# A change to a kernel

A Trainium2 kernel in raw Bass. Each change is traced through the code before it is run; then its result is given, and at the end why.

## The inputs

From the reference program:

~~~python
kernel_name = 'mk_conv_preact_d2_conv_nchw64_r2_44e20b'
~~~

The reference program's inputs, by name, type and shape:

~~~text
x: float32 [2, 32, 48, 48]
L0_conv_W1: float32 [16, 32]
L0_conv_b1: float32 [16]
L0_conv_a1: float32 [1]
L0_conv_W2: float32 [16, 32]
L0_conv_b2: float32 [16]
L0_conv_a2: float32 [1]
L0_conv_Wa: float32 [32, 32]
L0_conv_ba: float32 [32]
L0_conv_aa: float32 [1]
L0_conv_Wd: float32 [32, 32, 3, 3]
L0_conv_bd: float32 [32]
~~~

## The kernel

This version passes the check below. Parts that the changes do not touch are left out, as marked.

~~~python
from contextlib import ExitStack
import concourse.bass as bass
import concourse.mybir as mybir
import numpy as np
F32 = mybir.dt.float32
F32R = mybir.dt.float32r
ALU = mybir.AluOpType
ACT = mybir.ActivationFunctionType
AX = mybir.AxisListType
B, C, H, W = 2, 32, 48, 48
CR = C // 2
Q = H * W
HL, WL = H // 2, W // 2
L = HL * WL
HALF = L // 2
ROWS = 8
CHUNK = ROWS * W
NCH = Q // CHUNK
QUARTER = Q // 4
REFQ = L // 4
GN_EPS = 1e-5
NORM_EPS = 1e-4
SOFTMAX_SCALE = 10.0
TPC = 3
JW = W // TPC
NT = B * NCH * TPC
NG = B * NCH
LAG = 3
FILL = TPC * LAG
KP = WL + 1
PT = (HL + 2) * KP + 2
KROWS = 5
KB = 5
KEYS = [KROWS * KP] * 4 + [(HL - 4 * KROWS) * KP]
ZT = [1, 2, 3, 4, 5, 0]
P0, P1, P2, P3, P4, P5, PAIR0, Z1 = (0, 3), 6, 9, 12, 15, 18, (21, 24), 27
NTILES = 30
SLOT = [None, P1, P2, P3, P4, P5]
SUMS = {"pair0": 0, "z1": 3, "pair2": 6, "z2": 7, "z3": 12, "pair4": 15, "z4": 16}
SUMS_EVERY = {"pair0": 1, "z1": 1, "pair2": 2, "z2": 2, "z3": 1, "pair4": 2, "z4": 2}
NSUMS = 21
NTILE_EDGES = 3
NPOOL_EDGES = NTILE_EDGES
SUMS_FOR = [6, 12, 15, 21, 21, 21]
GP = W + 2
P_W1, P_W2, P_WA, P_WD = 0, 96, 192, 288
P_B1, P_B2, P_BA, P_A1, P_A2, P_AA, P_BD = 576, 577, 578, 579, 580, 581, 582
NP = 584
F_W1, F_WA, NF = 0, 96, 96 + 4 * C
HALFQ = Q // 2
BLOCKS = NCH + 2
SHIFTS = [(0, 3), (-1, 3), (1, 2)]
IM2COL = len(SHIFTS) + 3
EMPTIES = {"mean": "dve", "bias_2": "dve", "bias_1": "dve", "bias_a": "dve", "conv2": "dve", "conv1": "dve", "emb": "dve", "ek": "dve", "norm": "dve", "inorm": "dve", "zn": "act", "d1": "dve",
           "d2": "dve"}
BEFORE = [
# ... lines 57 to 59 left out
SPREAD = [
# ... lines 61 to 67 left out
SPLIT_LEAD = 10
def stages(b, *names):
    return [(name, b, i) for name, n in names for i in range(n)]
def side_jobs():
    before = [(name, 0, k) for name, parts in BEFORE for k in parts]
# ... lines 73 to 80 left out
def sums_done(b, name, jb):
    return NSUMS * b + SUMS[name] + SUMS_EVERY[name] * jb + 1
def program(nc, x, params, dct, x1_copy, out):
    before, gaps, behind = side_jobs()
# ... lines 85 to 91 left out
    def emptied(n):
        eng = EMPTIES[plan[n][0]]
        return eng, sum(EMPTIES[name] == eng for name, _, _ in plan[:n + 1])
    with ExitStack() as ctx:
        def sb(name, shape, dt=F32):
            return ctx.enter_context(nc.sbuf_tensor(name, shape, dt))
        def pb(name, shape):
            return ctx.enter_context(nc.psum_tensor(name, shape, F32))
        def sem(name):
            return ctx.enter_context(nc.semaphore(name))
        def sems(name, n=B):
            return [sem(f"{name}{i}") for i in range(n)]
        ident = sb("ident", [128, 128])
# ... lines 105 to 120 left out
        sign = sb("sign", [128, 3])
# ... lines 122 to 129 left out
        nt = sb("nt", [128, NTILES, PT])
        yh = sb("yh", [128, KB, CHUNK], F32R)
        yl = sb("yl", [128, KB, CHUNK], F32R)
        kh = [sb(f"kh{b}", [128, KB, 128], F32R) for b in range(B)]
        kl = [sb(f"kl{b}", [128, KB, 128], F32R) for b in range(B)]
        wdf = sb("wdf", [128, 128])
        wdh = sb("wdh", [128, 128], F32R)
        wdl = sb("wdl", [128, 128], F32R)
        th = sb("th", [128, CHUNK], F32R)
        tl = sb("tl", [128, CHUNK], F32R)
        vim = sb("vim", [128, Q])
        v2 = sb("v2", [128, Q])
        mh = sb("mh", [128, 2, CHUNK], F32R)
# ... lines 143 to 153 left out
        with ExitStack() as over:
            def tmp(name, shape, dt=F32):
                return over.enter_context(nc.sbuf_tensor(name, shape, dt))
# ... lines 157 to 172 left out
        res = [sb(f"res{b}", [2 * H, C // 2 * W]) for b in range(B)]
        ps = pb("ps", [128, 2, 512])
        zt = pb("zt", [128, 2, 512])
        yt = pb("yt", [128, 512])
        pd = pb("pd", [128, 512])
        pm = pb("pm", [128, 2, 512])
        s_par = sem("params_in")
        s_wdin = sem("output_weights_in")
# ... lines 181 to 189 left out
        s_tiles = sem("tile_edges_zeroed")
# ... lines 191 to 207 left out
        s_sign = sem("slope_signs")
        s_zero = sem("operands_zeroed")
        s_khi = sem("embed_high")
        s_wd = sem("output_weights_split")
        s_var = sems("variance")
        s_root = sems("inverse_root")
        s_x2 = sems("ref_x")
# ... lines 215 to 232 left out
        s_pn = sem("softmax")
        s_add = sem("row_sums")
        s_zt = sem("sums_turned")
        s_yh = sem("sums_high")
        s_yl = sem("sums_low")
        s_mb = sem("values_block_done")
        s_th = sem("values_high")
        s_tl = sem("values_low")
        s_wdm = sem("output_taps_done")
        s_fin = sem("x1_chunk")
        s_var2 = sems("variance2")
        s_root2 = sems("inverse_root2")
# ... lines 245 to 249 left out
        def F(ap):
            return ap.bitcast(F32)
        def bank(n):
            if n < nbefore:
                return (pm[:, 0, :], pm[:, 1, :], yt[:, :], pd[:, :])[n % 4]
            return pm[:, n % 2, :]
        def wait_emptied(eng, name, b, i):
            who, count = emptied(misc_no[name, b, i])
            eng.wait_ge(s_free[who], count)
        def group(eng, name, b, i):
            n = misc_no[name, b, i]
            eng.wait_ge(s_mf, n + 1)
            return bank(n)
        def strided(ap, start, *dims):
            return bass.AP(ap.tensor, ap.offset + start, [list(ap.ap[0])] + [list(d) for d in dims])
        def place_free(eng):
            eng.wait_ge(s_mf, misc_no["ek", B - 1, 1] + 1)
            for t in range(NCH):
                eng.wait_ge(s_mim[t], 16 * IM2COL * B)
            eng.wait_ge(s_wim[B - 1], 16 * IM2COL)
        def perform(jobs, handlers):
            for name, b, i in jobs:
                if name in handlers:
                    handlers[name](b, i)
        def x1(b):
            return v2[64 + C * b:64 + C * (b + 1), :]
        def scores_of(t):
            return zt if t < FILL and t % 2 else ps
        def tile_of(g, jb):
            b, t = g // NCH, g % NCH
            return (SLOT[t] if t else P0[b]) + jb
        def keys_at(tile, row, n, shift=0):
            at = (row + 1) * KP + 1 + shift
            return nt[:, tile, at:at + n]
        def chunk_rows(src, t, col=0, width=W):
            return strided(src, W * t + col, (W * NCH, ROWS), (1, width))
        def by_column_group(chunk):
            return strided(chunk, 0, (JW, ROWS), (JW * ROWS, TPC), (1, JW))
        def in_column_groups(src, t):
            return strided(src, CHUNK * t, (W, ROWS), (JW, TPC), (1, JW))
        def turned(bank, rows, dh=0, col=0, width=W):
            return strided(bank[0:rows, :], GP * (1 + dh) + 1 + col, (GP, ROWS), (1, width))
        @block.sync
        def _(sp):
            def load_x(b, quarters):
                src = x[b].rearrange("c h w -> c (h w)")
                if b:
                    sp.wait_ge(s_mf, misc_no["conv1", b - 1, ROWS - 1] + 1)
                for r in quarters:
                    sp.dma_start(x4[b][C * r:C * (r + 1), :],
                                 src[:, QUARTER * r:QUARTER * (r + 1)]).then_inc(s_x4[b], 16)
            def load_copies(b):
                if b:
                    sp.wait_ge(s_xl[b - 1], 2)
                for k in range(3):
                    sp.dma_start(x3f[C * k:C * (k + 1), :],
                                 x[b].rearrange("c h w -> c (h w)")).then_inc(s_x3[b], 16)
# ... lines 307 to 319 left out
            def ref_patches(b):
                sp.wait_ge(s_const, 6)
                sp.wait_ge(s_wimg[b], 1)
                if b:
                    sp.wait_ge(s_w[b - 1], 2)
                im2col(wimg, 1, WL, L, wim, wim8, slice(0, L), s_wim[b])
            def match_patches(b):
                sp.wait_ge(s_const, 6)
                sp.wait_ge(s_mimg[b], 1)
                for t in range(NCH):
                    if b:
                        sp.wait_ge(s_split, NCH * (b - 1) + t + 1)
                    im2col(mimg, 1 + CHUNK * t, CHUNK, CHUNK, vim, v2 if b or t else None, slice(CHUNK * t, CHUNK * (t + 1)), s_mim[t])
            def output_weights():
                sp.wait_ge(s_wdin, 1)
                for u in range(2):
                    for v in range(2):
                        for si in range(u + 1):
                            for sj in range(v + 1):
                                tap = 3 * (0 if si else u + 1) + (0 if sj else v + 1)
                                k, n = C * (2 * u + v), C * (2 * si + sj)
                                sp.dma_start(wdf[k:k + C, n:n + C],
                                             params[0:C, P_WD + C * tap:P_WD + C * (tap + 1)]).then_inc(s_wdin, 16)
            load_x(0, range(2))
            output_weights()
            load_copies(0)
            for b in range(B):
                sp.dma_start(x1(b), x[b].rearrange("c h w -> c (h w)")).then_inc(s_xin[b], 16)
            sp.dma_start(cosm[:, :], dct).then_inc(s_cos, 16)
            ref_patches(0)
            load_x(1, range(4))
            match_patches(0)
            load_copies(1)
            ref_patches(1)
            match_patches(1)
            for b in range(B):
                sp.wait_ge(s_fin, 4 * NCH * (b + 1))
                sp.dma_start(x1_copy[b], x1(b)).then_inc(s_x1out[b], 16)
                sp.wait_ge(s_x1out[b], 16)
                place_free(sp)
                pairs = x1_copy[b].rearrange("(p t) (h w) -> t h p w", t=2, w=W)
                for t in range(2):
                    dst = xr[b][H * t:H * (t + 1), :].rearrange("h (p w) -> h p w", w=W)
                    sp.dma_start(dst, pairs[t]).then_inc(s_xr[b], 16)
            for b in range(B):
                for i in range(2):
                    wait_emptied(sp, "d2", b, i)
                    dst = out[b].rearrange("(g p t) k l -> g t k p l", g=2, t=2)
                    for t in range(2):
# ... lines 369 to 372 left out
        def _(pool):
            chain = [0]
            def link(ins):
                chain[0] += 1
                ins.then_inc(pool_chain, 1)
                pool.wait_ge(pool_chain, chain[0])
# ... lines 379 to 387 left out
            def zeros():
                pool.memset(wdf[:, :], 0.0).then_inc(s_wdin, 1)
# ... lines 390 to 400 left out
            def inverse_root(m, half, var_ready, ready):
                pool.wait_ge(var_ready, 1)
                pool.tensor_tensor(m[:, 3:4], m[:, 1:2], half, ALU.pow).then_inc(ready, 1)
                pool.wait_ge(ready, 1)
            def mean(b, _):
                inverse_root(gm[b][:, :], mhalf[:, :], s_var[b], s_root[b])
            def squares(b, _):
# ... lines 408 to 412 left out
                src = wimg[32:64, 0:n]
                pool.tensor_tensor(sq[32:64, 1:1 + n], src, src, ALU.mult).then_inc(s_sqp[b], 1)
                pool.wait_ge(s_sqp[b], 1)
                pool.wait_ge(s_sq[b], 2)
# ... lines 417 to 419 left out
            def output_weights():
                pool.wait_ge(s_wdin, 1 + 16 * 9)
                pool.wait_ge(s_sign, 1)
                link(pool.tensor_tensor(wdf[:, :], wdf[:, :], sign[:, 2:3].to_broadcast([128, 128]), ALU.mult))
                link(pool.tensor_copy(wdh[:, :], wdf[:, :]))
                pool.tensor_tensor(wdl[:, :], wdf[:, :], F(wdh[:, :]), ALU.subtract).then_inc(s_wd, 1)
            def inverse_norms(b, _):
                wait_emptied(pool, "norm", b, 0)
                pool.tensor_tensor(nrm[:, 6:12], nrm[:, 0:6], mhalf[0:96, 0:1].to_broadcast([96, 6]),
                                   ALU.pow).then_inc(s_inv[b], 1)
                pool.wait_ge(s_inv[b], 1)
            def query_low(b, i):
# ... lines 432 to 437 left out
                low = by_column_group(mr[32:48, k, :])
                pool.tensor_tensor(low, in_column_groups(v2[32:48, :], i), F(low), ALU.subtract).then_inc(s_split, 1)
                pool.wait_ge(s_split, g + 1)
            def total(b, name, jb, dst, to, one, row1, other, row2, rows):
                n = KP * rows - 1
                pool.tensor_tensor(nt[:, dst, (to + 1) * KP + 1:(to + 1) * KP + 1 + n],
                                   nt[:, one, (row1 + 1) * KP + 1:(row1 + 1) * KP + 1 + n],
                                   nt[:, other, (row2 + 1) * KP + 1:(row2 + 1) * KP + 1 + n],
                                   ALU.add).then_inc(s_add, 1)
                pool.wait_ge(s_add, sums_done(b, name, jb))
            def row_sums(g, jb):
                b, t = g // NCH, g % NCH
                if t == 0:
                    return
                pool.wait_ge(s_pn, TPC * g + jb + 1)
                if t == 1:
                    total(b, "pair0", jb, PAIR0[b] + jb, -1, P0[b] + jb, -1, P1 + jb, 0, HL + 1)
                elif t == 2:
                    if b:
                        pool.wait_ge(s_zt, KB * (NCH * (b - 1) + 1))
                    total(b, "z1", jb, Z1 + jb, 0, PAIR0[b] + jb, -1, P2 + jb, 1, HL)
                elif t == 3:
                    if b and jb == 0:
                        pool.wait_ge(s_zt, KB * (NCH * (b - 1) + 5))
                        pool.memset(nt[:, P1:P5, 0:KP], 0.0).then_inc(s_edge, 1)
                        pool.wait_ge(s_edge, b)
                    total(b, "pair2", jb, P2 + jb, -1, P2 + jb, -1, P3 + jb, 0, HL + 1)
                    total(b, "z2", jb, P1 + jb, -1, P2 + jb, 0, P1 + jb, -1, HL)
                elif t == 4:
                    total(b, "z3", jb, P2 + jb, -1, P2 + jb, -1, P4 + jb, 1, HL)
                elif t == 5:
                    total(b, "pair4", jb, P4 + jb, -1, P4 + jb, -1, P5 + jb, 0, HL + 1)
                    total(b, "z4", jb, P3 + jb, -1, P4 + jb, 0, P3 + jb, -1, HL)
            def deviation(b, i):
                rows = slice(64 + C * b, 64 + C * (b + 1))
                inverse_root(mv2[rows, :], mhalf[rows, :], s_var2[b], s_root2[b])
# ... lines 474 to 477 left out
            output_weights()
            pool.wait_ge(s_wd, 1)
            for s in range(steps):
                if s < NT:
                    row_sums(s // TPC, s % TPC)
                for n in range(3):
                    perform(gaps.get((s, n), []), handlers)
            perform(behind, handlers)
        @block.tensor
        def _(pe):
            def misc(name, b, i):
                n = misc_no[name, b, i]
                if n < nbefore:
                    if n >= 4:
                        wait_emptied(pe, *plan[n - 4])
                else:
                    wait_emptied(pe, *plan[max(n - 2, nbefore - 1)])
                return bank(n)
            def mean(b, _):
                pe.wait_ge(s_stat[b], 1)
                if b == 0:
                    pe.wait_ge(s_comb, 1)
                o = misc("mean", b, 0)
                nc.tensor.matmul(o[:, 0:2], comb[:, :, :].rearrange("p q c -> p (q c)"), mv[:, :], start=True,
                                 stop=True).then_inc(s_mf, 1)
            def bias_2(b, _):
                pe.wait_ge(s_wb2[b], 1)
                o = misc("bias_2", b, 0)
                nc.tensor.matmul(o[0:96, 0:1], wb2[:, 0, :], gm[b][:, 2:3], start=True, stop=True).then_inc(s_mf, 1)
            def bias_1(b, _):
                if b == 0:
                    pe.wait_ge(s_wb1, 1)
                else:
                    pe.wait_ge(s_wsf[b], 2)
                o = misc("bias_1", b, 0)
                w = wb1[0:C, 0, :] if b == 0 else wsf[0:C, F_W1:F_W1 + 96]
                nc.tensor.matmul(o[0:96, 0:1], w, gm[b][0:C, 0:1], start=True, stop=True).then_inc(s_mf, 1)
            def bias_a(b, _):
                pe.wait_ge(s_wsf[b], 1)
                o = misc("bias_a", b, 0)
                nc.tensor.matmul(o[:, 0:1], wsf[0:C, F_WA:F_WA + 4 * C], gm[b][0:C, 0:1], start=True,
                                 stop=True).then_inc(s_mf, 1)
# ... lines 520 to 550 left out
                last.then_inc(s_mf, 1)
            def embed_turned(b, i):
                wait_emptied(pe, "emb", b, 1)
                o = misc("ek", b, i)
                for k, blk in enumerate(range(4) if i == 0 else range(4, 5)):
                    n, at = KEYS[blk], KROWS * KP * blk
                    last = nc.tensor.transpose(o[0:n, 128 * k:128 * (k + 1)], emb[:, at:at + n], ident[:, :])
                last.then_inc(s_mf, 1)
            def norm(b, _):
                pe.wait_ge(s_sv[b], 1)
                pe.wait_ge(s_const, 2)
                o = misc("norm", b, 0)
                for n in range(6):
                    last = nc.tensor.matmul(o[0:96, n:n + 1], sv[:, 96 * n:96 * (n + 1)], ones[0:96, 0:1], start=True,
                                            stop=True)
                last.then_inc(s_mf, 1)
            def inverse_norms(b, i):
                pe.wait_ge(s_inv[b], 1)
                o = misc("inorm", b, i)
                for n in range(3):
                    last = nc.tensor.matmul(o[:, 96 * n:96 * (n + 1)],
                                            nrm[:, 6 + 3 * i + n:7 + 3 * i + n].to_broadcast([96, 128]), ident[0:96, 0:96],
                                            start=True, stop=True)
                last.then_inc(s_mf, 1)
# ... lines 575 to 589 left out
            def turn(k, blk):
                b, i = k // NCH, k % NCH
                n, r = KEYS[blk], KROWS * blk
                m = KB * k + blk
                if blk == 0:
                    pe.wait_ge(s_add, NSUMS * b + SUMS_FOR[i])
                if m >= 2:
                    pe.wait_ge(s_yl, m - 1)
                else:
                    pe.wait_ge(s_ex, FILL)
                sources = ([(Z1, 0, 0)], [(P1, -1, 0)], [(P2, -1, 0)], [(P3, -1, 0)],
                           [(P4, -1, 0), (P0[b], 1, -1)], [(PAIR0[b], 0, 0), (P5, -1, 1)])[i]
                work = [(place + jb, dr, dh, JW * jb + dj, -dj) for place, dr, dh in sources
                        for jb in range(TPC) for dj in (0, -1, 1)]
                for at, (tile, dr, dh, col, shift) in enumerate(work):
                    last = nc.tensor.matmul(turned(zt[:, m % 2, :], n, dh, col, JW), keys_at(tile, r + dr, n, shift),
                                            ident[:, :], start=at == 0, stop=at == len(work) - 1, is_transpose=True,
                                            skip_group_check=True)
                last.then_inc(s_zt, 1)
            def values(k, blk):
                b, n = k // NCH, KEYS[blk]
                pe.wait_ge(s_yl, KB * k + blk + 1)
                if blk == 0:
                    if k % NCH == 0:
                        wait_emptied(pe, "ek", b, 1)
                    if k:
                        pe.wait_ge(s_tl, k)
                for at, (e, y) in enumerate(((kh, yh), (kh, yl), (kl, yh))):
                    last = nc.tensor.matmul(yt[:, 0:CHUNK], e[b][0:n, blk, :], y[0:n, blk, :],
                                            start=blk == 0 and at == 0, stop=blk == KB - 1 and at == 2)
                last.then_inc(s_mb, 1)
            def taps(k):
                pe.wait_ge(s_tl, k + 1)
                if k == 0:
                    pe.wait_ge(s_wd, 1)
                else:
                    pe.wait_ge(s_fin, 4 * k)
                for at, (d, y) in enumerate(((wdh, th), (wdh, tl), (wdl, th))):
                    last = nc.tensor.matmul(pd[:, 0:CHUNK], d[:, :], y[:, :], start=at == 0, stop=at == 2)
                last.then_inc(s_wdm, 1)
            def x1_turned(b, i):
                part = slice(64 + C * b, 64 + C * (b + 1))
                pe.wait_ge(s_xd[b], i + 1)
                o = misc("zn", b, i)
                for k in range(16):
                    at = W * (16 * i + k)
                    last = nc.tensor.transpose(o[0:W, C * k:C * (k + 1)], xd[part, at:at + W], ident[part, part])
                last.then_inc(s_mf, 1)
# ... lines 638 to 646 left out
            def cosine_h(b, i):
                pe.wait_ge(s_cosl, 1)
                wait_emptied(pe, "d1", b, i)
                o = misc("d2", b, i)
                cols = slice(CHUNK * i, CHUNK * (i + 1))
                for n, (lhs, rhs) in enumerate(((cosh, d1h), (cosh, d1l), (cosl, d1h))):
                    last = nc.tensor.matmul(o[0:2 * H, 0:CHUNK], lhs[:, :], rhs[:, cols], start=n == 0, stop=n == 2)
                last.then_inc(s_mf, 1)
# ... lines 655 to 659 left out
            for s in range(steps):
# ... lines 661 to 669 left out
                if k >= 0 and j == 0:
                    turn(k, 1)
                if k >= 0 and j == 1:
                    if k:
                        taps(k - 1)
                    values(k, 0)
                    turn(k, 2)
                if k >= 0 and j == 2:
# ... lines 678 to 683 left out
                if k >= 0 and j == 2:
                    values(k, 3)
            values(NG - 1, 4)
            taps(NG - 1)
            perform(behind, handlers)
        @block.scalar
        def _(act):
            def zeros():
                act.wait_ge(s_const, 2)
                def zero(dst, done):
                    shape = list(dst.shape)
                    one = strided(ones[0:shape[0], :], 0, *[(0, n) for n in shape[1:]])
                    nc.scalar.activation(dst, one, ACT.Copy, scale=0.0).then_inc(done, 1)
                zero(nt[:, :, 0:KP], s_tiles)
                zero(nt[:, :, PT - KP - 2:], s_tiles)
                zero(strided(nt[:, 0, :], KP, (PT, NTILES), (KP, HL)), s_tiles)
                zero(mr[:, :, :], s_zero)
                for b in range(B):
                    zero(wr[b][:, :], s_zero)
            def x3_high(b, i):
                act.wait_ge(s_x3[b], 48)
                if b:
                    act.wait_ge(s_mf, misc_no["emb", b - 1, 1] + 1)
                cols = slice(HALFQ * i, HALFQ * (i + 1))
                nc.scalar.activation(x3[:, cols], x3f[:, cols], ACT.Copy).then_inc(s_xh[b], 1)
            def ninth_taps(b, _):
                act.wait_ge(s_const, 6)
                act.wait_ge(s_mimg[b], 1)
                at = 1 + 2 * CHUNK + SHIFTS[2][0]
                for n in range(3):
                    nc.scalar.dma_start(v2[CR * n:CR * (n + 1), 0:CHUNK],
                                        mimg[64:64 + CR, at:at + CHUNK]).then_inc(s_mim[0], 16)
            def residual(b, _):
                act.wait_ge(s_xin[b], 16)
                act.wait_ge(s_bd6, 1)
                part = slice(64 + C * b, 64 + C * (b + 1))
                nc.scalar.activation(v2[part, :], v2[part, :], ACT.Identity, bias=bd6[part, 0:1]).then_inc(s_xres[b], 1)
# ... lines 721 to 729 left out
            def embed_high(b, i):
                o = group(act, "ek", b, i)
                n, first, blocks = (KEYS[0], 0, 4) if i == 0 else (KEYS[4], 4, 1)
                nc.scalar.activation(kh[b][0:n, first:first + blocks, :],
                                     o[0:n, 0:128 * blocks].rearrange("p (k c) -> p k c", c=128),
                                     ACT.Copy).then_inc(s_khi, 1)
# ... lines 736 to 747 left out
            def squares(b, _):
                act.wait_ge(s_const, 6)
                act.wait_ge(s_wimg[b], 1)
                if b:
                    act.wait_ge(s_sv[b - 1], 1)
                n = L + 2 * WL
                nc.scalar.activation(sq[0:32, 1:1 + n], wimg[0:32, 1:1 + n], ACT.Square).then_inc(s_sq[b], 1)
                nc.scalar.activation(sq[64:96, 1:1 + n], wimg[64:96, 2:2 + n], ACT.Square).then_inc(s_sq[b], 1)
            def keys_high(b, i):
                if b == 0:
                    act.wait_ge(s_zero, 3)
                cols = slice(HALF * i, HALF * (i + 1))
                act.wait_ge(s_wsc[b], i + 1)
                nc.scalar.activation(wh[b][:, cols], wim[:, cols], ACT.Copy).then_inc(s_whi[b], 1)
                wait_emptied(act, "inorm", b, i)
                nc.scalar.activation(wr[b][0:48, cols], wim8[0:48, cols], ACT.Copy).then_inc(s_whi[b], 1)
            def exp(t):
                g, jb = t // TPC, t % TPC
                act.wait_ge(s_mx, t + 1)
                if t == 0:
                    act.wait_ge(s_tiles, NTILE_EDGES)
                if g > NCH:
                    act.wait_ge(s_zt, KB * (g - NCH + 1))
                nc.scalar.activation(strided(nt[:, tile_of(g, jb), :], KP + 1, (KP * HL // 2, 2), (KP, HL // 2), (1, WL)),
                                     strided(scores_of(t)[:, 0, :], 0, (512, 2), (WL, HL // 2), (1, WL)), ACT.Exp,
                                     bias=negm[:, t % 2:t % 2 + 1], accum_out=psm[:, t % 2:t % 2 + 1]).then_inc(s_ex, 1)
            def softmax(t):
                k = t % 2
                act.wait_ge(s_rec, t + 1)
                tile = nt[:, tile_of(t // TPC, t % TPC), KP + 1:KP + KP * HL]
                nc.scalar.activation(tile, tile, ACT.Copy, scale=rps[:, k:k + 1]).then_inc(s_pn, 1)
            def sums_high(k, blk):
                n, m = KEYS[blk], KB * k + blk
                act.wait_ge(s_zt, m + 1)
                if k:
                    act.wait_ge(s_mb, m - KB + 1)
                nc.scalar.activation(yh[0:n, blk, :].rearrange("p (h j) -> p h j", j=W), turned(zt[:, m % 2, :], n),
                                     ACT.Copy).then_inc(s_yh, 1)
            def values_high(k):
                act.wait_ge(s_mb, KB * (k + 1))
                if k:
                    act.wait_ge(s_wdm, k)
                nc.scalar.activation(th[:, :], yt[:, 0:CHUNK], ACT.Copy).then_inc(s_th, 1)
            def x1_turned(b, i):
                if i == 0:
                    if b:
                        act.wait_ge(s_mf, misc_no["d1", b - 1, 1] + 1)
                    else:
                        place_free(act)
                o = group(act, "zn", b, i)
                nc.scalar.activation(zn[:, :, 16 * i:16 * (i + 1)], o[0:W, 0:512].rearrange("w (h c) -> w c h", c=C),
                                     ACT.Copy).then_inc(s_free["act"], 1)
            def cosine_w(b, i):
                if b and i == 0:
                    act.wait_ge(s_mf, misc_no["d2", b - 1, 1] + 1)
                o = group(act, "d1", b, i)
                nc.scalar.activation(d1h[:, CHUNK * i:CHUNK * (i + 1)], o[0:2 * H, 0:CHUNK], ACT.Copy).then_inc(s_d1h, 1)
# ... lines 805 to 820 left out
            for s in range(steps):
# ... lines 822 to 828 left out
                perform(gaps.get((s, 0), []), handlers)
                if k >= 0 and j == 0:
                    sums_high(k, 0)
                    if k:
                        values_high(k - 1)
                if k >= 0 and j == 1:
                    sums_high(k, 2)
                perform(gaps.get((s, 1), []), handlers)
                if s + 1 < NT:
                    softmax(s + 1)
                if k >= 0 and j == 2:
                    sums_high(k, 4)
                perform(gaps.get((s, 2), []), handlers)
            values_high(NG - 1)
            perform(behind, handlers)
        @block.vector
        def _(dve):
            chain = [0]
            def link(ins):
                chain[0] += 1
                ins.then_inc(dve_chain, 1)
                dve.wait_ge(dve_chain, chain[0])
            def row_statistics(src, rows, stats, chunks):
                for i in chunks:
                    link(nc.vector.bn_stats(stats[rows, i, :], src[:, CHUNK * i:CHUNK * (i + 1)]))
            def variance(rows, stats, m, var_ready):
                link(nc.vector.bn_aggr(m[rows, 0:2], stats[rows, :, :]))
                nc.vector.tensor_scalar_add(m[rows, 1:2], m[rows, 1:2], GN_EPS).then_inc(var_ready, 1)
# ... lines 857 to 865 left out
            def mean(b, _):
                o = group(dve, "mean", b, 0)
                link(nc.vector.tensor_copy(gm[b][:, 0:1], o[:, 0:1]))
                link(nc.vector.scalar_tensor_tensor(out=gm[b][:, 2:3], in0=gm[b][:, 0:1], scalar=gm[b][:, 0:1],
                                                    in1=o[:, 1:2], op0=ALU.mult, op1=ALU.subtract))
                nc.vector.tensor_scalar(gm[b][:, 1:2], gm[b][:, 2:3], -1.0, GN_EPS, ALU.mult, ALU.add).then_inc(s_var[b], 1)
                dve.wait_ge(s_var[b], 1)
                nc.vector.tensor_scalar_mul(gm[b][:, 2:3], o[:, 0:1], 4.0).then_inc(s_free["dve"], 1)
            def x3_low(b, i):
                dve.wait_ge(s_xh[b], i + 1)
                part, cols = slice(C, 2 * C), slice(HALFQ * i, HALFQ * (i + 1))
                nc.vector.tensor_tensor(x3[part, cols], x3f[part, cols], F(x3[part, cols]),
                                        ALU.subtract).then_inc(s_xl[b], 1)
            def constants():
                dve.wait_ge(s_const, 1)
                quarters = strided(ident[:, :], 0, (1, C), (C, 4))
                link(nc.vector.tensor_reduce(comb1[:, :], quarters, AX.X, ALU.add))
                nc.vector.tensor_scalar_mul(comb[:, :, :], strided(comb1[:, :], 0, (0, 4), (1, C)), 0.25).then_inc(s_comb, 1)
                link(nc.vector.tensor_reduce(mask[:, :], ident[:, :].rearrange("p (q c) -> p q c", c=C), AX.X, ALU.add))
                link(nc.vector.memset(F(wsta[:, :]), 0.0))
                link(nc.vector.memset(emb[:, :], 0.0))
# ... lines 887 to 932 left out
            def biases(name, b, rows, col):
                o = group(dve, name, b, 0)
                link(nc.vector.scalar_tensor_tensor(out=bias[0:rows, col:col + 1], in0=par[0:rows, P_B1 + col:P_B1 + col + 1],
                                                    scalar=sign[0:rows, col:col + 1], in1=o[0:rows, 0:1], op0=ALU.mult,
                                                    op1=ALU.subtract))
                nc.vector.tensor_tensor(sbias[0:rows, col:col + 1], bias[0:rows, col:col + 1],
                                        par[0:rows, P_A1 + col:P_A1 + col + 1], ALU.mult).then_inc(s_free["dve"], 1)
            def edges(image, row, rows, ready):
                link(nc.vector.memset(strided(image[32:64, :], row, (row, rows)), 0.0))
                nc.vector.memset(strided(image[64:96, :], 1, (row, rows)), 0.0).then_inc(ready, 1)
# ... lines 943 to 978 left out
            def embed(b, i):
                if b and i == 0:
                    dve.wait_ge(s_mf, misc_no["ek", b - 1, 1] + 1)
                prelu("emb", b, i, 128, 2, strided(emb[:, :], HL // 2 * KP * i, (KP, HL // 2), (1, WL)))
# ... lines 983 to 990 left out
            def norms(b, _):
                o = group(dve, "norm", b, 0)
                nc.vector.tensor_scalar_max(nrm[:, 0:6], o[0:96, 0:6], NORM_EPS ** 2).then_inc(s_free["dve"], 1)
# ... lines 994 to 1009 left out
            def maximum(t):
                dve.wait_ge(s_sc, t + 1)
                nc.vector.tensor_reduce(negm[:, t % 2:t % 2 + 1], scores_of(t)[:, :, 0:HALF], AX.XY, ALU.max,
                                        negate=True).then_inc(s_mx, 1)
            def inverse_sum(t):
                k = t % 2
                dve.wait_ge(s_ex, t + 1)
                nc.vector.reciprocal(rps[:, k:k + 1], psm[:, k:k + 1]).then_inc(s_rec, 1)
            def sums_low(k, blk):
                n, m = KEYS[blk], KB * k + blk
                dve.wait_ge(s_yh, m + 1)
                if k:
                    dve.wait_ge(s_mb, m - KB + 1)
                nc.vector.tensor_tensor(yl[0:n, blk, :].rearrange("p (h j) -> p h j", j=W), turned(zt[:, m % 2, :], n),
                                        F(yh[0:n, blk, :]).rearrange("p (h j) -> p h j", j=W),
                                        ALU.subtract).then_inc(s_yl, 1)
            def values_low(k):
                dve.wait_ge(s_th, k + 1)
                if k:
                    dve.wait_ge(s_wdm, k)
                nc.vector.tensor_tensor(tl[:, :], yt[:, 0:CHUNK], F(th[:, :]), ALU.subtract).then_inc(s_tl, 1)
            def finish(k, n):
                b, t = k // NCH, ZT[k % NCH]
                if n == 0:
                    dve.wait_ge(s_wdm, k + 1)
                    if k % NCH == 0:
                        dve.wait_ge(s_xres[b], 1)
                si, sj = n // 2, n % 2
                rows = ROWS - 1 if si and t == NCH - 1 else ROWS
                cols = W - sj
                image = strided(x1(b), W * (t + si) + sj, (W * NCH, rows), (1, cols))
                tap = strided(pd[C * n:C * (n + 1), :], 0, (W, rows), (1, cols))
                nc.vector.scalar_tensor_tensor(out=image, in0=tap, scalar=1.0 / 6.0, in1=image, op0=ALU.mult,
                                               op1=ALU.add).then_inc(s_fin, 1)
                dve.wait_ge(s_fin, 4 * k + n + 1)
            def x1_rows(b):
                return slice(64 + C * b, 64 + C * (b + 1))
            def x1_statistics(b, i):
                row_statistics(x1(b), x1_rows(b), bnst2, (i,))
            def x1_deviation(b, _):
                variance(x1_rows(b), bnst2, mv2, s_var2[b])
# ... lines 1051 to 1060 left out
            def cosine_w_low(b, i):
                o = group(dve, "d1", b, i)
                dve.wait_ge(s_d1h, 2 * b + i + 1)
                cols = slice(CHUNK * i, CHUNK * (i + 1))
                nc.vector.tensor_tensor(d1l[:, cols], o[0:2 * H, 0:CHUNK], F(d1h[:, cols]),
                                        ALU.subtract).then_inc(s_free["dve"], 1)
            def cosine_split(b, _):
                if b == 0:
                    dve.wait_ge(s_cos, 16)
                    link(nc.vector.tensor_copy(cosh[:, :], cosm[:, :]))
                    nc.vector.tensor_tensor(cosl[:, :], cosm[:, :], F(cosh[:, :]), ALU.subtract).then_inc(s_cosl, 1)
            def result(b, i):
                if i == 0:
                    dve.wait_ge(s_xr[b], 16 * 2)
                o = group(dve, "d2", b, i)
                cols = slice(CHUNK * i, CHUNK * (i + 1))
                nc.vector.tensor_tensor(res[b][:, cols], o[0:2 * H, 0:CHUNK], xr[b][:, cols],
                                        ALU.add).then_inc(s_free["dve"], 1)
# ... lines 1079 to 1091 left out
            for s in range(steps):
# ... lines 1093 to 1105 left out
                    inverse_sum(s + 1)
                if k >= 0 and j == 0:
                    sums_low(k, 0)
                    if k:
                        values_low(k - 1)
                perform(gaps.get((s, 1), []), handlers)
                if k >= 0 and j == 1:
                    sums_low(k, 2)
# ... lines 1114 to 1117 left out
                        finish(k - 1, 3)
                    sums_low(k, 4)
                perform(gaps.get((s, 2), []), handlers)
            values_low(NG - 1)
            for n in range(4):
                finish(NG - 1, n)
            perform(behind, handlers)
def kernel(**inputs):
# ... lines 1126 to 1132 left out
        rows = slice(32 * r, 32 * (r + 1))
# ... lines 1134 to 1148 left out
    ins = [nc.dram_tensor(n, v.shape, F32, kind="ExternalInput").ap() for n, v in arrays.items()]
    out = nc.dram_tensor("out", (B, C, H, W), F32, kind="ExternalOutput").ap()
    x1_copy = nc.dram_tensor("x1_copy", (B, C, H * W), F32, kind="Internal").ap()
# ... lines 1152 to 1154 left out
~~~

## The check

Each version is built for the chip and then run in the instruction-level simulator with its race detector on. The run must end, and the outputs must be finite and agree with the reference within bounds. A version can fail by a data race, a semaphore race, a deadlock, NaN or inf, wrong values, a read of memory that it has not written, or a refusal by the build. The simulator fills memory that was never written with NaN and refuses most reads of bytes that still belong to an earlier tile.

## Change 1, to the kernel above

~~~diff
--- before.py
+++ after.py
@@ -33,15 +33,16 @@
 KB = 5
 KEYS = [KROWS * KP] * 4 + [(HL - 4 * KROWS) * KP]
 ZT = [1, 2, 3, 4, 5, 0]
-P0, P1, P2, P3, P4, P5, PAIR0, Z1 = (0, 3), 6, 9, 12, 15, 18, (21, 24), 27
+P0, P1, P2, P3, P4, P5, PAIR0 = 0, 3, 6, 9, 12, 15, (18, 21)
+DOWN0, UP5 = 24, 27
 NTILES = 30
-SLOT = [None, P1, P2, P3, P4, P5]
-SUMS = {"pair0": 0, "z1": 3, "pair2": 6, "z2": 7, "z3": 12, "pair4": 15, "z4": 16}
-SUMS_EVERY = {"pair0": 1, "z1": 1, "pair2": 2, "z2": 2, "z3": 1, "pair4": 2, "z4": 2}
-NSUMS = 21
-NTILE_EDGES = 3
+SLOT = [P0, P1, P2, P3, P4, P5]
+SUMS = {"pair0": 0, "z1": 3, "pair2": 6, "z2": 7, "z3": 12, "pair4": 15, "z4": 16, "z5": 21, "z0": 24}
+SUMS_EVERY = {"pair0": 1, "z1": 1, "pair2": 2, "z2": 2, "z3": 1, "pair4": 2, "z4": 2, "z5": 1, "z0": 1}
+NSUMS = 27
+NTILE_EDGES = 4
 NPOOL_EDGES = NTILE_EDGES
-SUMS_FOR = [6, 12, 15, 21, 21, 21]
+SUMS_FOR = [6, 12, 15, 21, 24, 27]
 GP = W + 2
 P_W1, P_W2, P_WA, P_WD = 0, 96, 192, 288
 P_B1, P_B2, P_BA, P_A1, P_A2, P_AA, P_BD = 576, 577, 578, 579, 580, 581, 582
@@ -133,10 +134,6 @@
         kh = [sb(f"kh{b}", [128, KB, 128], F32R) for b in range(B)]
         kl = [sb(f"kl{b}", [128, KB, 128], F32R) for b in range(B)]
         wdf = sb("wdf", [128, 128])
-        wdh = sb("wdh", [128, 128], F32R)
-        wdl = sb("wdl", [128, 128], F32R)
-        th = sb("th", [128, CHUNK], F32R)
-        tl = sb("tl", [128, CHUNK], F32R)
         vim = sb("vim", [128, Q])
         v2 = sb("v2", [128, Q])
         mh = sb("mh", [128, 2, CHUNK], F32R)
@@ -173,8 +170,7 @@
         res = [sb(f"res{b}", [2 * H, C // 2 * W]) for b in range(B)]
         ps = pb("ps", [128, 2, 512])
         zt = pb("zt", [128, 2, 512])
-        yt = pb("yt", [128, 512])
-        pd = pb("pd", [128, 512])
+        yt = pb("yt", [128, 2, 512])
         pm = pb("pm", [128, 2, 512])
         s_par = sem("params_in")
         s_wdin = sem("output_weights_in")
@@ -208,7 +204,9 @@
         s_sign = sem("slope_signs")
         s_zero = sem("operands_zeroed")
         s_khi = sem("embed_high")
-        s_wd = sem("output_weights_split")
+        s_wd = sem("output_weights_signed")
+        s_down0 = sems("row_after_shifted_in", TPC)
+        s_up5 = sems("row_before_shifted_in", TPC)
         s_var = sems("variance")
         s_root = sems("inverse_root")
         s_x2 = sems("ref_x")
@@ -235,10 +233,7 @@
         s_zt = sem("sums_turned")
         s_yh = sem("sums_high")
         s_yl = sem("sums_low")
-        s_mb = sem("values_block_done")
-        s_th = sem("values_high")
-        s_tl = sem("values_low")
-        s_wdm = sem("output_taps_done")
+        s_mb = sem("taps_block_done")
         s_fin = sem("x1_chunk")
         s_var2 = sems("variance2")
         s_root2 = sems("inverse_root2")
@@ -251,7 +246,7 @@
             return ap.bitcast(F32)
         def bank(n):
             if n < nbefore:
-                return (pm[:, 0, :], pm[:, 1, :], yt[:, :], pd[:, :])[n % 4]
+                return (pm[:, 0, :], pm[:, 1, :], yt[:, 0, :], yt[:, 1, :])[n % 4]
             return pm[:, n % 2, :]
         def wait_emptied(eng, name, b, i):
             who, count = emptied(misc_no[name, b, i])
@@ -276,8 +271,8 @@
         def scores_of(t):
             return zt if t < FILL and t % 2 else ps
         def tile_of(g, jb):
-            b, t = g // NCH, g % NCH
-            return (SLOT[t] if t else P0[b]) + jb
+            t = g % NCH
+            return SLOT[t] + jb
         def keys_at(tile, row, n, shift=0):
             at = (row + 1) * KP + 1 + shift
             return nt[:, tile, at:at + n]
@@ -287,8 +282,8 @@
             return strided(chunk, 0, (JW, ROWS), (JW * ROWS, TPC), (1, JW))
         def in_column_groups(src, t):
             return strided(src, CHUNK * t, (W, ROWS), (JW, TPC), (1, JW))
-        def turned(bank, rows, dh=0, col=0, width=W):
-            return strided(bank[0:rows, :], GP * (1 + dh) + 1 + col, (GP, ROWS), (1, width))
+        def turned(bank, rows, col=0, width=W):
+            return strided(bank[0:rows, :], 1 + col, (GP, ROWS), (1, width))
         @block.sync
         def _(sp):
             def load_x(b, quarters):
@@ -340,6 +335,18 @@
                                 k, n = C * (2 * u + v), C * (2 * si + sj)
                                 sp.dma_start(wdf[k:k + C, n:n + C],
                                              params[0:C, P_WD + C * tap:P_WD + C * (tap + 1)]).then_inc(s_wdin, 16)
+            def row_after(b):
+                for jb in range(TPC):
+                    sp.wait_ge(s_pn, TPC * NCH * b + jb + 1)
+                    if b:
+                        sp.wait_ge(s_add, sums_done(b - 1, "z5", jb))
+                    sp.dma_start(nt[0:128 - JW, DOWN0 + jb, :], nt[JW:128, P0 + jb, :]).then_inc(s_down0[jb], 16)
+            def row_before(b):
+                for jb in range(TPC):
+                    sp.wait_ge(s_pn, TPC * (NCH * (b + 1) - 1) + jb + 1)
+                    if b:
+                        sp.wait_ge(s_add, sums_done(b - 1, "z0", jb))
+                    sp.dma_start(nt[JW:128, UP5 + jb, :], nt[0:128 - JW, P5 + jb, :]).then_inc(s_up5[jb], 16)
             load_x(0, range(2))
             output_weights()
             load_copies(0)
@@ -349,10 +356,16 @@
             ref_patches(0)
             load_x(1, range(4))
             match_patches(0)
+            sp.wait_ge(s_tiles, NTILE_EDGES)
+            row_after(0)
             load_copies(1)
             ref_patches(1)
             match_patches(1)
+            row_before(0)
+            row_after(1)
             for b in range(B):
+                if b:
+                    row_before(b)
                 sp.wait_ge(s_fin, 4 * NCH * (b + 1))
                 sp.dma_start(x1_copy[b], x1(b)).then_inc(s_x1out[b], 16)
                 sp.wait_ge(s_x1out[b], 16)
@@ -420,9 +433,7 @@
             def output_weights():
                 pool.wait_ge(s_wdin, 1 + 16 * 9)
                 pool.wait_ge(s_sign, 1)
-                link(pool.tensor_tensor(wdf[:, :], wdf[:, :], sign[:, 2:3].to_broadcast([128, 128]), ALU.mult))
-                link(pool.tensor_copy(wdh[:, :], wdf[:, :]))
-                pool.tensor_tensor(wdl[:, :], wdf[:, :], F(wdh[:, :]), ALU.subtract).then_inc(s_wd, 1)
+                pool.tensor_tensor(wdf[:, :], wdf[:, :], sign[:, 2:3].to_broadcast([128, 128]), ALU.mult).then_inc(s_wd, 1)
             def inverse_norms(b, _):
                 wait_emptied(pool, "norm", b, 0)
                 pool.tensor_tensor(nrm[:, 6:12], nrm[:, 0:6], mhalf[0:96, 0:1].to_broadcast([96, 6]),
@@ -445,17 +456,24 @@
                                    nt[:, other, (row2 + 1) * KP + 1:(row2 + 1) * KP + 1 + n],
                                    ALU.add).then_inc(s_add, 1)
                 pool.wait_ge(s_add, sums_done(b, name, jb))
+            def wrapped_sums(b, jb):
+                for n in (2 * jb, 2 * jb + 1):
+                    name, at = ("z5", "z0")[n // TPC], n % TPC
+                    if name == "z5":
+                        total(b, "z5", at, P4 + at, -1, P4 + at, -1, DOWN0 + at, 1, HL)
+                    else:
+                        pool.wait_ge(s_up5[at], 16 * (b + 1))
+                        total(b, "z0", at, PAIR0[b] + at, 0, PAIR0[b] + at, 0, UP5 + at, -1, HL)
             def row_sums(g, jb):
                 b, t = g // NCH, g % NCH
                 if t == 0:
                     return
                 pool.wait_ge(s_pn, TPC * g + jb + 1)
                 if t == 1:
-                    total(b, "pair0", jb, PAIR0[b] + jb, -1, P0[b] + jb, -1, P1 + jb, 0, HL + 1)
+                    total(b, "pair0", jb, PAIR0[b] + jb, -1, P0 + jb, -1, P1 + jb, 0, HL + 1)
                 elif t == 2:
-                    if b:
-                        pool.wait_ge(s_zt, KB * (NCH * (b - 1) + 1))
-                    total(b, "z1", jb, Z1 + jb, 0, PAIR0[b] + jb, -1, P2 + jb, 1, HL)
+                    pool.wait_ge(s_down0[jb], 16 * (b + 1))
+                    total(b, "z1", jb, P0 + jb, 0, PAIR0[b] + jb, -1, P2 + jb, 1, HL)
                 elif t == 3:
                     if b and jb == 0:
                         pool.wait_ge(s_zt, KB * (NCH * (b - 1) + 5))
@@ -480,6 +498,8 @@
             for s in range(steps):
                 if s < NT:
                     row_sums(s // TPC, s % TPC)
+                if s >= TPC * NCH and s // TPC % NCH == 0:
+                    wrapped_sums(s // TPC // NCH - 1, s % TPC)
                 for n in range(3):
                     perform(gaps.get((s, n), []), handlers)
             perform(behind, handlers)
@@ -551,10 +571,12 @@
                 last.then_inc(s_mf, 1)
             def embed_turned(b, i):
                 wait_emptied(pe, "emb", b, 1)
+                pe.wait_ge(s_wd, 1)
                 o = misc("ek", b, i)
                 for k, blk in enumerate(range(4) if i == 0 else range(4, 5)):
                     n, at = KEYS[blk], KROWS * KP * blk
-                    last = nc.tensor.transpose(o[0:n, 128 * k:128 * (k + 1)], emb[:, at:at + n], ident[:, :])
+                    last = nc.tensor.matmul(o[0:n, 128 * k:128 * (k + 1)], emb[:, at:at + n], wdf[:, :], start=True,
+                                            stop=True)
                 last.then_inc(s_mf, 1)
             def norm(b, _):
                 pe.wait_ge(s_sv[b], 1)
@@ -597,12 +619,10 @@
                     pe.wait_ge(s_yl, m - 1)
                 else:
                     pe.wait_ge(s_ex, FILL)
-                sources = ([(Z1, 0, 0)], [(P1, -1, 0)], [(P2, -1, 0)], [(P3, -1, 0)],
-                           [(P4, -1, 0), (P0[b], 1, -1)], [(PAIR0[b], 0, 0), (P5, -1, 1)])[i]
-                work = [(place + jb, dr, dh, JW * jb + dj, -dj) for place, dr, dh in sources
-                        for jb in range(TPC) for dj in (0, -1, 1)]
-                for at, (tile, dr, dh, col, shift) in enumerate(work):
-                    last = nc.tensor.matmul(turned(zt[:, m % 2, :], n, dh, col, JW), keys_at(tile, r + dr, n, shift),
+                place, dr = ((P0, 0), (P1, -1), (P2, -1), (P3, -1), (P4, -1), (PAIR0[b], 0))[i]
+                work = [(place + jb, JW * jb + dj, -dj) for jb in range(TPC) for dj in (0, -1, 1)]
+                for at, (tile, col, shift) in enumerate(work):
+                    last = nc.tensor.matmul(turned(zt[:, m % 2, :], n, col, JW), keys_at(tile, r + dr, n, shift),
                                             ident[:, :], start=at == 0, stop=at == len(work) - 1, is_transpose=True,
                                             skip_group_check=True)
                 last.then_inc(s_zt, 1)
@@ -612,21 +632,12 @@
                 if blk == 0:
                     if k % NCH == 0:
                         wait_emptied(pe, "ek", b, 1)
-                    if k:
-                        pe.wait_ge(s_tl, k)
+                    if k >= 2:
+                        pe.wait_ge(s_fin, 4 * (k - 1))
                 for at, (e, y) in enumerate(((kh, yh), (kh, yl), (kl, yh))):
-                    last = nc.tensor.matmul(yt[:, 0:CHUNK], e[b][0:n, blk, :], y[0:n, blk, :],
+                    last = nc.tensor.matmul(yt[:, k % 2, 0:CHUNK], e[b][0:n, blk, :], y[0:n, blk, :],
                                             start=blk == 0 and at == 0, stop=blk == KB - 1 and at == 2)
                 last.then_inc(s_mb, 1)
-            def taps(k):
-                pe.wait_ge(s_tl, k + 1)
-                if k == 0:
-                    pe.wait_ge(s_wd, 1)
-                else:
-                    pe.wait_ge(s_fin, 4 * k)
-                for at, (d, y) in enumerate(((wdh, th), (wdh, tl), (wdl, th))):
-                    last = nc.tensor.matmul(pd[:, 0:CHUNK], d[:, :], y[:, :], start=at == 0, stop=at == 2)
-                last.then_inc(s_wdm, 1)
             def x1_turned(b, i):
                 part = slice(64 + C * b, 64 + C * (b + 1))
                 pe.wait_ge(s_xd[b], i + 1)
@@ -670,8 +681,6 @@
                 if k >= 0 and j == 0:
                     turn(k, 1)
                 if k >= 0 and j == 1:
-                    if k:
-                        taps(k - 1)
                     values(k, 0)
                     turn(k, 2)
                 if k >= 0 and j == 2:
@@ -684,7 +693,6 @@
                 if k >= 0 and j == 2:
                     values(k, 3)
             values(NG - 1, 4)
-            taps(NG - 1)
             perform(behind, handlers)
         @block.scalar
         def _(act):
@@ -696,7 +704,8 @@
                     nc.scalar.activation(dst, one, ACT.Copy, scale=0.0).then_inc(done, 1)
                 zero(nt[:, :, 0:KP], s_tiles)
                 zero(nt[:, :, PT - KP - 2:], s_tiles)
-                zero(strided(nt[:, 0, :], KP, (PT, NTILES), (KP, HL)), s_tiles)
+                zero(strided(nt[:, 0, :], KP, (PT, NTILES - 2 * TPC), (KP, HL)), s_tiles)
+                zero(nt[:, DOWN0:NTILES, KP:PT - KP - 2], s_tiles)
                 zero(mr[:, :, :], s_zero)
                 for b in range(B):
                     zero(wr[b][:, :], s_zero)
@@ -766,7 +775,7 @@
                 act.wait_ge(s_mx, t + 1)
                 if t == 0:
                     act.wait_ge(s_tiles, NTILE_EDGES)
-                if g > NCH:
+                if g >= NCH:
                     act.wait_ge(s_zt, KB * (g - NCH + 1))
                 nc.scalar.activation(strided(nt[:, tile_of(g, jb), :], KP + 1, (KP * HL // 2, 2), (KP, HL // 2), (1, WL)),
                                      strided(scores_of(t)[:, 0, :], 0, (512, 2), (WL, HL // 2), (1, WL)), ACT.Exp,
@@ -783,11 +792,6 @@
                     act.wait_ge(s_mb, m - KB + 1)
                 nc.scalar.activation(yh[0:n, blk, :].rearrange("p (h j) -> p h j", j=W), turned(zt[:, m % 2, :], n),
                                      ACT.Copy).then_inc(s_yh, 1)
-            def values_high(k):
-                act.wait_ge(s_mb, KB * (k + 1))
-                if k:
-                    act.wait_ge(s_wdm, k)
-                nc.scalar.activation(th[:, :], yt[:, 0:CHUNK], ACT.Copy).then_inc(s_th, 1)
             def x1_turned(b, i):
                 if i == 0:
                     if b:
@@ -829,8 +833,6 @@
                 perform(gaps.get((s, 0), []), handlers)
                 if k >= 0 and j == 0:
                     sums_high(k, 0)
-                    if k:
-                        values_high(k - 1)
                 if k >= 0 and j == 1:
                     sums_high(k, 2)
                 perform(gaps.get((s, 1), []), handlers)
@@ -839,7 +841,6 @@
                 if k >= 0 and j == 2:
                     sums_high(k, 4)
                 perform(gaps.get((s, 2), []), handlers)
-            values_high(NG - 1)
             perform(behind, handlers)
         @block.vector
         def _(dve):
@@ -1023,22 +1024,17 @@
                 nc.vector.tensor_tensor(yl[0:n, blk, :].rearrange("p (h j) -> p h j", j=W), turned(zt[:, m % 2, :], n),
                                         F(yh[0:n, blk, :]).rearrange("p (h j) -> p h j", j=W),
                                         ALU.subtract).then_inc(s_yl, 1)
-            def values_low(k):
-                dve.wait_ge(s_th, k + 1)
-                if k:
-                    dve.wait_ge(s_wdm, k)
-                nc.vector.tensor_tensor(tl[:, :], yt[:, 0:CHUNK], F(th[:, :]), ALU.subtract).then_inc(s_tl, 1)
             def finish(k, n):
                 b, t = k // NCH, ZT[k % NCH]
                 if n == 0:
-                    dve.wait_ge(s_wdm, k + 1)
+                    dve.wait_ge(s_mb, KB * (k + 1))
                     if k % NCH == 0:
                         dve.wait_ge(s_xres[b], 1)
                 si, sj = n // 2, n % 2
                 rows = ROWS - 1 if si and t == NCH - 1 else ROWS
                 cols = W - sj
                 image = strided(x1(b), W * (t + si) + sj, (W * NCH, rows), (1, cols))
-                tap = strided(pd[C * n:C * (n + 1), :], 0, (W, rows), (1, cols))
+                tap = strided(yt[C * n:C * (n + 1), k % 2, :], 0, (W, rows), (1, cols))
                 nc.vector.scalar_tensor_tensor(out=image, in0=tap, scalar=1.0 / 6.0, in1=image, op0=ALU.mult,
                                                op1=ALU.add).then_inc(s_fin, 1)
                 dve.wait_ge(s_fin, 4 * k + n + 1)
@@ -1106,8 +1102,6 @@
                     inverse_sum(s + 1)
                 if k >= 0 and j == 0:
                     sums_low(k, 0)
-                    if k:
-                        values_low(k - 1)
                 perform(gaps.get((s, 1), []), handlers)
                 if k >= 0 and j == 1:
                     sums_low(k, 2)
@@ -1118,7 +1112,6 @@
                         finish(k - 1, 3)
                     sums_low(k, 4)
                 perform(gaps.get((s, 2), []), handlers)
-            values_low(NG - 1)
             for n in range(4):
                 finish(NG - 1, n)
             perform(behind, handlers)
~~~

### Trace

1. Hunks in order.
 - Constants: tiles renumbered P0=0, P1=3, P2=6, P3=9, P4=12, P5=15, PAIR0=(18,21), DOWN0=24, UP5=27. `SUMS` gains z5 and z0, `NSUMS` becomes 27, `NTILE_EDGES` 4.
 - Buffers: `wdh/wdl/th/tl` and `pd` go; `yt` becomes two banks.
 - Semaphores: `s_down0`, `s_up5` (three each) are new; `s_th/s_tl/s_wdm` go.
 - `bank`, `tile_of`, `turned`: new names, no row offset.
 - SP: `row_after`, `row_before` DMAs between `nt` tiles.
 - Pool: `wdf` signed in place; `wrapped_sums` added; z1 lands in P0.
 - PE: `embed_turned` multiplies by `wdf`; `turn` has one source per sum; `values` alternates banks; `taps` goes.
 - ACT: fourth zeroing, `g >= NCH`, `values_high` gone.
 - DVE: `finish` reads `yt`; `values_low` gone.

2. Space. `nt` stays at 30 tiles and SBUF shrinks. PSUM is ps 2 + zt 2 + yt 2 + pm 2 = 8 banks, as `ps, zt, yt, pd, pm` gave. It fits.

3. Is the folded weight algebra right? Formerly pd = wdf^T (E y), with E the embedding. Now `matmul(o, emb[:, at:at+n], wdf)` gives emb^T wdf, [n,128]. `values` then computes (emb^T wdf)^T y = wdf^T emb y, equal to the old result. The sign multiplies wdf rows, which is still the contracted index. Both operands are fp32. Four matmuls each with start=True fill disjoint 128-column ranges of one bank; the Trainium skill's PSUM page says `first_mm` clears bits and not data, and none of these accumulates later, so the earlier columns survive.

4. Who writes wdf before that read? Pool zeroes it, SP waits `s_wdin` 1 and issues (1+2)*(1+2)=9 DMAs, and Pool waits `1 + 16 * 9`, multiplies and increments `s_wd`; PE has `pe.wait_ge(s_wd, 1)`. Could this wait deadlock? Pool runs `output_weights()` before its step loop. An ek job among the gaps is safe. The lists BEFORE and SPREAD and Pool's code before that call are left out, so the case of ek lying ahead of a job Pool needs cannot be decided.

5. Zeroing. PT=26*25+2=652. The first two writes cover 0:25 and 625:652 of all tiles; the third covers column 0 of rows in tiles 0..23; the fourth covers 25:625 of tiles 24..29. Four increments match `NTILE_EDGES = 4`, which SP and exp both wait for. DOWN0 partitions 112..127 and UP5 partitions 0..15 thus remain zero and written.

6. Do the sums mean the same? Partition is 16*row+column.
 - DOWN0[0:112] <- P0[16:128] gives row m the value of row m+1; UP5 gives row m-1. These replace dh=-1 and dh=+1 placements.
 - z1: P0[r] = pair0[r-1] + p2[r+1], read with dr=0.
 - z5: P4[r-1] = pair4[r-1] + down0[r+1] = p4[r-1]+p5[r]+p0'[r+1], read with dr=-1.
 - z0: PAIR0[r] = pair0[r] + up5[r-1], read with dr=0.
 All agree with the removed source lists. Index ends: DOWN0 from 51, 599 long, ends at 649, inside 652. PE's last read of P0 for block 4 runs to 526+1+99=626, in the zeroed tail. For z5, P4 index 601 is read only for a pad key (element 99, shift 1) and is finite; the embedding's pad key is taken as zero from `memset(emb)`, and z4 in P3 has the same shape.

7. Counting `s_add`. Batch 0 leaves 21 at step 17. At steps 18, 19, 20 `row_sums` returns (t=0) and `wrapped_sums` issues z5[0], z5[1]; z5[2], z0[0]; z0[1], z0[2], giving 22..27. `sums_done` gives 21+at+1 and 24+at+1. Batch 1 begins at 27. Its wrapped sums fall at s=36..38, where 36//3=12 and 12%6=0, b=1. `steps` is not printed, but turn(11) lags those steps by LAG=3 groups. `SUMS_FOR` 24 and 27 match.

8. Does z1 overwrite P0 while the DMA reads it? Pool has `pool.wait_ge(s_down0[jb], 16 * (b + 1))`; the skill's DMA page says the full 16 means the data landed. pair0 read P0 earlier and Pool waited on `s_add`. Closed for both batches, since each jb has its own semaphore.

9. Reuse of tiles in batch 1.
 - exp g=6 writes P0, and waits `s_zt` 5: turn(0) complete, hence z1 and the DMA before it.
 - g=7, 8, 9 wait 10, 15, 20 for P1, P2, P3. g=10 waits 25: z5's turn on P4 done. g=11 waits 30: z0 turned, hence UP5 DMA finished with P5.
 - DOWN0 rewrite waits z5 of batch 0; UP5 rewrite waits z0.
 - z2..z5 dirty row -1 of P1..P4; the memset covers `P1:P5` = 3..14 after `s_zt` 25, exactly those. P0 and P5 rows -1 are never written by a sum.

10. yt banks. values(0) and values(1) need none of the removed waits. values(2) waits `s_fin` 4, which is finish(0, 3); values(11) waits 40, finish(9, 3) = 4*9+4. `finish` waits `s_mb` KB*(k+1), so the closing matmul is done, and the next group writes the other bank. Early misc jobs also use both yt banks; values(0) waits for ek's emptying, and a later ek job waits `plan[max(n - 2, nbefore - 1)]`. That holds if ek is a gap job, which the printed lines cannot show.

11. Removed blocks. yh and yl reuse was held by `s_mb`, still in `sums_high` and `sums_low`. The old `s_tl` and `s_wdm` waits guarded only yt, th, tl and pd. `turned` now starts at 1+col, for writer and readers alike; largest index is 350+49=399.

12. SP order. row_after(0) waits softmax 0..2, and load_copies(1) now sits behind it. A batch-1 `x3_high` in an ACT gap before softmax(2) would lock, yet load_copies(1) also waits `s_xl[0]` 2; the gap lists are left out. match_patches(1) needs splits 1..6, all before batch 1 scores; then row_before(0) serves Pool's step 19. For batch 1, row_before follows `s_fin` 24 and `place_free`, due near step 28, while z0 is wanted at 37. No cycle appears.

13. Weighing: every new tile access has an ordering wait, and the arithmetic matches. The riskiest access is z1 written over P0 under the shift DMA, closed by the `s_down0` wait; the remaining doubt is placement of unprinted jobs against the new `s_wd` and SP waits. The forecast is that the version passes.

Verdict before the run: it passes the check (chance of passing: 82 in 100).

### Result

The version passed the check. It also gave the right result on a Trainium2 chip.

## Why change 1 passed

A near version failed with a semaphore race:

~~~text
SemaphoreRace: Pool (I-325) waits for semaphore $150 row_after_shifted_in >= 16, which can be met by SP (I-120) (incremented it to 16) and also by SP (I-124) (incremented it to 48): on hardware the wait may pass after either.
~~~

From that version to this one:

~~~diff
--- before.py
+++ after.py
@@ -206,6 +206,6 @@
         s_khi = sem("embed_high")
         s_wd = sem("output_weights_signed")
-        s_down0 = sem("row_after_shifted_in")
-        s_up5 = sem("row_before_shifted_in")
+        s_down0 = sems("row_after_shifted_in", TPC)
+        s_up5 = sems("row_before_shifted_in", TPC)
         s_var = sems("variance")
         s_root = sems("inverse_root")
@@ -341,5 +341,5 @@
                     if b:
                         sp.wait_ge(s_add, sums_done(b - 1, "z5", jb))
-                    sp.dma_start(nt[0:128 - JW, DOWN0 + jb, :], nt[JW:128, P0 + jb, :]).then_inc(s_down0, 16)
+                    sp.dma_start(nt[0:128 - JW, DOWN0 + jb, :], nt[JW:128, P0 + jb, :]).then_inc(s_down0[jb], 16)
             def row_before(b):
                 for jb in range(TPC):
@@ -347,5 +347,5 @@
                     if b:
                         sp.wait_ge(s_add, sums_done(b - 1, "z0", jb))
-                    sp.dma_start(nt[JW:128, UP5 + jb, :], nt[0:128 - JW, P5 + jb, :]).then_inc(s_up5, 16)
+                    sp.dma_start(nt[JW:128, UP5 + jb, :], nt[0:128 - JW, P5 + jb, :]).then_inc(s_up5[jb], 16)
             load_x(0, range(2))
             output_weights()
@@ -463,5 +463,5 @@
                         total(b, "z5", at, P4 + at, -1, P4 + at, -1, DOWN0 + at, 1, HL)
                     else:
-                        pool.wait_ge(s_up5, 16 * (TPC * b + at + 1))
+                        pool.wait_ge(s_up5[at], 16 * (b + 1))
                         total(b, "z0", at, PAIR0[b] + at, 0, PAIR0[b] + at, 0, UP5 + at, -1, HL)
             def row_sums(g, jb):
@@ -473,5 +473,5 @@
                     total(b, "pair0", jb, PAIR0[b] + jb, -1, P0 + jb, -1, P1 + jb, 0, HL + 1)
                 elif t == 2:
-                    pool.wait_ge(s_down0, 16 * (TPC * b + jb + 1))
+                    pool.wait_ge(s_down0[jb], 16 * (b + 1))
                     total(b, "z1", jb, P0 + jb, 0, PAIR0[b] + jb, -1, P2 + jb, 1, HL)
                 elif t == 3:
~~~

The place most easily broken is the signalling of the new shift DMAs. `row_after` starts three copies per batch. Between two starts it waits on `s_pn`, and for batch 1 on `s_add`, but never on the earlier copy's completion, so several can be in flight.

The near version counted them all on one `s_down0`. Its message names Pool's wait for >= 16, which SP I-120 (to 16) or I-124 (to 48) can meet. That is likely the z1 wait for `jb` 0 against the first and third copies. The Trainium skill's DMA page gives the rule: two DMAs in flight must not share a semaphore when a wait counts only the earlier one, since engine completions of the later one can fill the count. z1 could then overwrite P0 under an unfinished copy, or a later sum could read stale DOWN0.

`sems("row_after_shifted_in", TPC)` with `pool.wait_ge(s_down0[jb], 16 * (b + 1))` leaves one copy per semaphore in flight. Batch 1's increment cannot come early: SP first waits `sums_done(b - 1, "z5", jb)`, and Pool issues that sum after passing the batch 0 wait. `s_up5` is held the same way by "z0". The near version's `s_up5` line had the same form; the message names only `s_down0`.

The trace in hindsight. Steps 8 and 9 decided it. Step 8 named the per-`jb` semaphore and the full 16. Step 9 named the z5 and z0 waits before DOWN0 and UP5 are rewritten, which also keep batch 1's increments behind batch 0's waits. Step 8 did not spell out that a shared count would race.

A count in step 7 looks wrong. Steps 4, 10 and 12 rested on left-out job placement. Step 7's "lags those steps by LAG=3 groups" is one group too many if the left-out `k` is `s // TPC - LAG`, as the names suggest: turn(11) then falls in group 14, two groups after the wrapped sums in group 12. The order that the step argues for still holds.

The pass settles in the simulator that the new `s_wd` wait and the SP order cause no deadlock, and that the `ek` placement leaves the `yt` banks free of a race. The chip result was also right.

To carry over. When a change adds several DMAs that can be in flight together, check for each wait that every increment on its semaphore that it does not count is ordered behind the wait or behind the increments that it counts; a completion semaphore for each DMA makes this easy to see.
